# A change to a kernel

A Trainium2 kernel in raw Bass for eight cores. Each change is traced through the code before it is run; then its result is given, and at the end why.

## The inputs

From the reference program:

~~~python
kernel_name = 'mk_decoder_preln_d1_seqx_r4_3db0e2'
~~~

The reference program's inputs, by name, type and shape, before any split over the cores:

~~~text
x: float32 [8, 512, 512]
ctx_2048: float32 [8, 64, 512]
itok_BxS_0_1023: int32 [8, 512]
L0_attn_wq: float32 [512, 512]
L0_attn_wk: float32 [512, 256]
L0_attn_wv: float32 [512, 256]
L0_attn_wo: float32 [512, 512]
L0_xattn_W_kvc: float32 [512, 128]
L0_xattn_W_dq: float32 [512, 192]
L0_xattn_W_uq: float32 [192, 2048]
L0_xattn_W_qr: float32 [192, 1024]
L0_xattn_W_uk: float32 [128, 2048]
L0_xattn_W_kr: float32 [128, 64]
L0_xattn_W_uv: float32 [128, 2048]
L0_xattn_W_o: float32 [2048, 512]
L0_ffn_w_gate: float32 [2048, 512]
L0_ffn_w_up: float32 [2048, 512]
L0_ffn_w_down: float32 [512, 2048]
~~~

## The kernel

This version passes the check below. Parts that the changes do not touch are left out, as marked.

~~~python
from contextlib import ExitStack
import concourse.bass as bass
from concourse import mybir
P = 128
F32 = mybir.dt.float32
F32R = mybir.dt.float32r
BF16 = mybir.dt.bfloat16
F8 = mybir.dt.float8e4
I32 = mybir.dt.int32
ALU = mybir.AluOpType
ACT = mybir.ActivationFunctionType
AX = mybir.AxisListType
NCORES = 8
S, D = 512, 512
NT, KC = S // P, D // P
# ... lines 16 to 19 left out
F = 2048
FC, FG = F // P, F // 512
EPS = 1e-5
NEG = -1e30
MAGIC = 12582912.0
SELF_SCALE = float(HD) ** -0.5
X_SCALE = float(P + R) ** -0.5
C512 = float(D) ** -0.5
C2048 = float(F) ** -0.5
STACKED = 6 * 16
MAX_JOBS = [(8 * (n // 16) + 2 * (n % 4), n % 16 // 4, 2 + 2 * (n % 3)) for n in range(32)]
BESIDE = [("none",), ("values", 2, 0), ("values", 2, 1), ("values", 3, 0), ("values", 3, 1), ("none",), ("outputs", 0),
          ("none",), ("outputs", 1), ("none",), ("outputs", 2), ("none",), ("outputs", 3), ("none",), ("none",), ("none",),
          ("none",), ("outputs", 4), ("none",), ("outputs", 5), ("none",), ("outputs", 6), ("none",), ("outputs", 7),
          ("none",), ("none",), ("none",), ("none",), ("none",), ("none",), ("none",), ("none",)]
SIGNS_BESIDE = [13, 16, 24, 27]
SUMS_BESIDE = [15, 18, 26, 29]
MAXIMA_AT = 2
WEIGHED = [6, 0, 6, 0]
TOTAL_BANK = [0, 0, 5]
FRONT_BANK = [7, 6, 0, 7]
GATE_BANK = [1, 3, 1, 3]
UP_BANK = [[2, 4, 5, 6], [2, 4, 5, 6], [2, 0, 6, 2], [2, 0, 6, 7]]
HIDDEN_BANK = [[4, 5, 6, 7], [4, 5, 6, 7], [4, 5, 6, 7], [2, 3, 4, 5]]
DOWN_T_BANK = [[2, 3], [2, 3], [0, 6], [0, 6]]
DOWN_BANK = [1, 0, 1, 7]
SEMAPHORES = """
x_in0 x_in1 x_in2 x_in3 in_ident in_ctx in_wk in_wq in_wv in_rope in_wuk in_wuqT in_wuv in_wox0 in_wox1 in_wox2 in_wox3
# ... lines 48 to 54 stand in the diff
xt_lo low_half high_half hid_sum hid_diff had2_ps f2sc f2round f2int
f2int_tail f2intT_ps f2intT f2intT_tail down_ps y dve_step pool_step
""".split()
def block_kernel(nc, x, seg, ctxT, wq, wk, wv, wo, wkvc, wdq, wuqT, wqr, wuk, wkr2, wkrs2, wuv, wox,
                 gateT, upT, downT, had, rope_self, rope_cross, krope, iota, ident, out):
    ctx = ExitStack()
    with ctx:
        base, end = 16512, 229344
        at_byte = [base]
        def room(size):
            start = at_byte[0]
            at_byte[0] += (size + 31) // 32 * 32
            assert at_byte[0] <= end, at_byte[0] - end
            return start
        def place(name, shape, dt, offset=None):
            size = {F32: 4, F32R: 4, I32: 4, BF16: 2, F8: 1}[dt]
            for n in shape[1:]:
                size *= n
            return nc.alloc_sbuf_tensor_at(name, shape, dt, offset=room(size) if offset is None else offset)
        A_W = room(16384)
        wq_sb = place("wq_sb", [P, KC, D], F32, A_W)
        wk_sb = place("wk_sb", [P, KC, G * HD], F32, A_W + 8192)
        wv_sb = place("wv_sb", [P, KC, G * HD], F32, A_W + 12288)
        wo_sb = place("wo_sb", [P, KC, D], F32, A_W)
        wqr0 = place("wqr0", [QH, H * R], F32, A_W + 8192)
        wqr1 = place("wqr1", [QH, H * R], F32, A_W + 12288)
        A_ROT = room(16384)
        rot = place("rot", [P, 4, S], F32, A_ROT)
# ... lines 83 to 85 left out
        A_ROPE = room(4096)
        rope_sb = place("rope_sb", [P, 2, S], F32, A_ROPE)
        wdq_sb = place("wdq_sb", [P, KC, QC], F32, A_ROPE)
        ident_f = place("ident_f", [P, P], F32)
        ident_b = place("ident_b", [P, P], BF16)
        ones = place("ones", [P, P], F32)
        iota_sb = place("iota_sb", [P, LK], F32)
        maskt = place("maskt", [P, NT, LK], F32)
        mask_lo = place("mask_lo", [P, LK], F32)
        xcur = place("xcur", [P, NT, D], F32)
        seg_i = place("seg_i", [P, NT], I32)
        seg_f = place("seg_f", [P, NT], F32)
        seg_8 = place("seg_8", [P, NT], F32)
        stats = place("stats", [P, 12, 6], F32)
        mv = place("mv", [P, 12, 2], F32)
        vare = place("vare", [P, 12], F32)
        rstd = place("rstd", [P, 12], F32)
        mhalf = place("mhalf", [P, 1], F32)
        negmax = place("negmax", [P, NT, H], F32)
        negsplit = place("negsplit", [P, 2, NT, H], F32R)
        xmax = place("xmax", [P, NT, H], F32)
        xsum = place("xsum", [P, NT, H], F32)
        xrec = place("xrec", [P, NT, H], F32)
        fs = place("fs", [P, NT, 8], F32)
        f2s = place("f2s", [P, NT, 8], F32)
        gmax = place("gmax", [P, NT, FG], F32)
        wabs = place("wabs", [P, 3, 4], F32)
# ... lines 113 to 118 stand in the diff
        A_AK = room(8192)
        ak0 = place("ak0", [QH, H * LK], F32, A_AK)
        ak1 = place("ak1", [QH, H * LK], F32, A_AK + 4096)
        kd = place("kd", [P, 2, P], F32)
        A_ST = room(32768)
        wst = place("wst", [P, KC * F], F32, A_ST)
        gate_w = place("gate_w", [P, KC, F], F8)
        A_UP = room(8192)
        up_w = place("up_w", [P, KC, F], F8, A_UP)
        qs = place("qs", [P, H, S], F32R, A_Q)
        ks = place("ks", [P, G, S], F32R, A_K)
        vw = place("vw", [P, NT, G * HD], F32, A_V)
        pt = [place(f"pt{n}", [P, 1024], F32, A_P + 4096 * n if n < 4 else A_W + 8192 + 4096 * (n - 4)) for n in range(6)]
        parts1 = place("parts1", [P, 4, S], F32R, A_VP + 7168)
        psum = place("psum", [P, 2, 1024], F32, A_ROT + 8192)
        xT = place("xT", [P, KC, S], F32, A_XT)
        xq_hi = place("xq_hi", [P, KC, S], F32R, A_UP)
        xq_lo = place("xq_lo", [P, KC, S], F32R, A_AK)
        wq_hi = place("wq_hi", [P, KC, D], F32R, A_ST + 16384)
        wq_lo = place("wq_lo", [P, KC, D], F32R, A_ST + 24576)
        aT = place("aT", [P, KC, S], F32, A_XT)
        xn = place("xn", [P, 2, D], F32, A_XN)
        rows = place("rows", [H, S], F32R, A_XN)
        rcp = place("rcp", [P, S], F32, A_XN + 2048)
        vp = place("vp", [P, HP, D], F32, A_VP)
        ctxT_sb = place("ctxT_sb", [P, KC, LK], F32, A_VP)
        wkvc_sb = place("wkvc_sb", [P, KC, KVC], F32, A_VP + 1024)
# ... lines 146 to 179 left out
        fv2 = place("fv2", [P, F], F32, A_Q)
        f2q = place("f2q", [P, 2, F], BF16, A_VP)
        f2qT = place("f2qT", [P, FC, P], BF16, A_Q + 28672)
        ps = ctx.enter_context(nc.psum_tensor("ps", [P, 8, 512], F32))
        sems = {n: ctx.enter_context(nc.semaphore(n)) for n in SEMAPHORES}
        ternary_w = (gate_w, up_w, down_w)
# ... lines 186 to 197 left out
        def _(sp):
# ... lines 199 to 201 left out
            def load_ffn(n, quarters=range(4)):
                w = (gateT, upT, downT)[n].rearrange("(c p) n -> p c n", p=P)
                to = wst[:, :].rearrange("p (c n) -> p c n", n=w.shape[2])
                for quarter in quarters:
                    if n:
                        sp.wait_ge(sems["ternary"], 4 * n + quarter - 3)
                    c = slice(w.shape[1] // 4 * quarter, w.shape[1] // 4 * (quarter + 1))
                    load(f"in_ffn{quarter}", (to[:, c, :], w[:, c, :]))
# ... lines 210 to 273 left out
        def _(pe):
# ... lines 275 to 294 left out
            def project_keys(odd, half):
                pe.wait_ge(sems["xt"], 2 * half + 2)
                pe.wait_ge(sems["in_wk"], 16)
                q = slice(256 * half, 256 * half + 256)
# ... lines 299 to 304 left out
            def project(j):
                pe.wait_ge(sems["xq_lo"], 2)
                pe.wait_ge(sems["wq_lo" if j == 1 else "wq_lo2"], 1)
                for odd in range(2):
                    b = 2 + 2 * j + odd
                    take(b)
                    cols = slice((2 * j - 2 + odd) * P, (2 * j - 1 + odd) * P)
                    for c in range(KC):
                        mm = three_products(ps[:, b, :], wq_hi[:, c, cols], wq_lo[:, c, cols], xq_hi[:, c, :], xq_lo[:, c, :],
# ... lines 314 to 360 left out
            def sum_weights(n):
                pe.wait_ge(sems["wabs"], 4 * n + 4)
                b = TOTAL_BANK[n]
                take(b)
                pe.matmul(ps[:, b, 0:4], ones[:, :], wabs[:, n, :], start=True, stop=True).then_inc(sems["wtot_ps"], 1)
                reader[b] = ("wtot", n + 1)
# ... lines 367 to 412 left out
            def denominators(c, part=0, parts=1):
# ... lines 414 to 418 left out
                for strip in range(4):
                    cols = slice(512 * (strip % 2), 512 * (strip % 2) + 512)
                    p = pt[(8 * c + 2 * part + 2 + strip // 2) % 6][:, cols] if part else psum[:, strip // 2, cols]
# ... lines 422 to 452 left out
            def rope_queries(half):
# ... lines 454 to 456 left out
                for p in range(HP):
# ... lines 458 to 460 left out
                    q = slice(256 * half, 256 * half + 256)
                    cols = slice(p * P, (p + 1) * P)
                    for k in range(2):
                        mm = three_products(ps[:, b, 0:256], wqr_hi[k][:, cols], wqr_lo[k][:, cols], qc[k][:, q],
# ... lines 465 to 467 left out
            def cross_scores(t):
                pe.wait_ge(sems["ak_lo"], 2)
                q = slice(t * P, t * P + P)
                ql = slice((t % 2) * P, (t % 2) * P + P)
                for hb in range(2):
                    b = 4 + 2 * (t % 2) + hb
                    take(b)
                    cols = slice(512 * hb, 512 * hb + 512)
                    for k in range(2):
                        three_products(ps[:, b, :], qc[k][:, q], qc_lo[k][:, q], ak_hi[k][:, cols], ak_lo[k][:, cols], k == 0)
# ... lines 478 to 563 left out
            def ffn_down(t):
                if t == 0:
                    pe.wait_ge(sems["ternary"], 12)
# ... lines 567 to 601 left out
            for n in range(32):
# ... lines 603 to 608 left out
                elif work == "outputs":
                    values_to_outputs(which[0], which[0] % 2)
                elif n >= 28:
# ... lines 612 to 614 left out
            sum_weights(0)
# ... lines 616 to 618 left out
            scores(0)
            scores(1)
            for j in range(0, 2 * H, 2):
                if j + 2 == H:
                    pe.wait_ge(sems["rows_in"], 64)
                if j + 2 < 2 * H:
                    scores(j + 2)
                    scores(j + 3)
                if j == MAXIMA_AT:
                    maxima_to_rows(1)
                weigh(j // 8, j % 8 // 2)
                if j and j % 8 == 0:
                    denominators(j // 8 - 1)
                if j >= 2 * H - 4:
                    if j == 2 * H - 4:
                        denominators(KC - 1, 0, 3)
                    denominators(KC - 1, (j - 2 * H + 6) // 2, 3)
            pe.wait_ge(sems["in_wo"], 16)
            pe.wait_ge(sems["at"], KC - 1)
            for t in range(2):
                project_out(t, range(KC - 1))
            pe.wait_ge(sems["at"], KC)
            for t in range(2):
                project_out(t, (KC - 1,))
            for t in range(2, NT):
                project_out(t, range(KC))
            transposes_of_xn(4, 4)
# ... lines 646 to 657 stand in the diff
            rope_queries(1)
# ... lines 659 to 669 stand in the diff
            pe.wait_ge(sems["in_had"], 16)
            ffn_rotate(0)
            transposes_of_xn(9, FRONT_BANK[1])
            cross_out(3, range(4))
            pe.wait_ge(sems["ident_b"], 1)
            ffn_integers(0)
            ffn_rotate(1)
            cross_out(3, range(4, HP))
            pe.wait_ge(sems["ternary"], 8)
            for t in range(NT + 3):
                if t < NT:
                    ffn_gate_up(t, (0, 1))
                if t + 1 < NT:
                    ffn_integers(t + 1)
                if t + 2 < NT:
                    transposes_of_xn(8 + t + 2, FRONT_BANK[t + 2])
                if t < NT:
                    ffn_gate_up(t, (2, 3))
                if 2 <= t < NT + 2:
                    ffn_hidden_rotate(t - 2)
                if t + 2 < NT:
                    ffn_rotate(t + 2)
                if t >= 3:
                    ffn_down_transposes(t - 3, (1,) if t < NT + 2 else (0, 1))
                    ffn_down(t - 3)
        @block.scalar
        def _(act):
            def copy_out(name, k, to, b, cols=512):
                act.wait_ge(sems[name + "_ps"], k)
                act.copy(to, ps[0:to.shape[0], b, 0:cols]).then_inc(sems[name], 1)
            def evacuate_xt(n, b, to):
                act.wait_ge(sems["xt_ps"], n + 1)
                act.copy(to, ps[:, b, :].rearrange("p (c q) -> p c q", c=KC)).then_inc(sems["xt"], 1)
            def high_parts(j):
                act.wait_ge(sems["rope_c"], 2 * j + 2)
                if j == 2:
                    act.wait_ge(sems["stack0"], STACKED)
                for odd in range(2):
                    act.copy((parts1 if j == 1 else parts)[:, odd, :], rot[:, 2 * odd, :]).then_inc(sems["rope_h"], 1)
            def signs(n, quarter):
                act.wait_ge(sems[f"in_ffn{quarter}"], 16 * (n + 1))
                cols = slice(F * quarter, F * (quarter + 1))
                w = ternary_w[n][:, :, :].rearrange("p c n -> p (c n)")[:, cols]
                act.activation(w, wst[:, cols], ACT.Sign, saturate=False).then_inc(sems["signs"], 1)
            def sums(n, quarter):
                act.wait_ge(sems["signs"], 4 * n + quarter + 1)
# ... lines 716 to 724 stand in the diff
            def maxima(hg):
                act.wait_ge(sems["nmt_ps"], hg + 1)
                if hg:
                    act.wait_ge(sems["rows_in"], 32)
                act.copy(rows[:, :], ps[0:H, 0, :]).then_inc(sems["nmt"], 1)
            def exponentials(j):
                act.wait_ge(sems["st_ps"], j + 1)
                if j >= 6:
                    act.wait_ge(sems["pv"], (j - 6) // 2 + 1)
                    act.wait_ge(sems["high_sum" if j % 2 else "low_sum"], (j - 6) // 4 + 1)
                b0 = 2 + 2 * (j % 2)
                act.activation(pt[j % 6][:, :], ps[:, b0:b0 + 2, :].rearrange("p b q -> p (b q)"), ACT.Exp,
                               scale=SELF_SCALE).then_inc(sems["probs"], 1)
            def cross_exp(t):
                act.wait_ge(sems["centred"], t + 1)
                e = ex[:, t % 2, :, :].rearrange("p h k -> p (h k)")
                act.activation(e, e, ACT.Exp, scale=X_SCALE).then_inc(sems["xexp"], 1)
            def cross_evacuate(t):
                for hb in range(2):
                    act.wait_ge(sems["pt_ps"], 2 * t + hb + 1)
                    if t > 1:
                        act.wait_ge(sems["xo_ps"], t - 1)
                    act.copy(ptx[t % 2][:, 4 * hb:4 * hb + 4, :].rearrange("p c q -> p (c q)"), ps[:, hb, :]
                             ).then_inc(sems["ptx"], 1)
            def ffn_xt(t):
                if t:
                    act.wait_ge(sems["had_ps"], t)
                evacuate_xt(8 + t, FRONT_BANK[t], xT3[:, :, :])
            def ffn_round(t):
                act.wait_ge(sems["fsc"], t + 1)
                act.activation(fv[:, :], ps[:, FRONT_BANK[t], :], ACT.Copy, bias=MAGIC, scale=fs[:, t, 2:3]
# ... lines 756 to 759 left out
                act.activation(fq[:, :], fv[:, :], ACT.Copy, bias=-MAGIC).then_inc(sems["fint"], 1)
# ... lines 761 to 775 left out
            def ffn_round2(t):
                act.wait_ge(sems["f2sc"], t + 1)
                for half in range(2):
# ... lines 779 to 781 left out
                    cols = slice(1024 * half, 1024 * half + 1024)
                    act.activation(fv2[:, cols], ps[:, b0:b0 + 2, :].rearrange("p b q -> p (b q)"), ACT.Copy, bias=MAGIC,
                                   scale=f2s[:, t, 2:3]).then_inc(sems["f2round"], 1)
            def ffn_integers2(t):
                for half in range(2) if t < 2 else (1,):
                    cols = slice(1024 * half, 1024 * half + 1024)
# ... lines 788 to 790 left out
                    act.activation(f2q[:, t % 2, cols], fv2[:, cols], ACT.Copy, bias=-MAGIC).then_inc(sems["f2int"], 1)
# ... lines 792 to 800 left out
            for t in range(NT):
                q = slice(t * P, (t + 1) * P)
# ... lines 803 to 806 left out
            for half in range(2):
                cols = slice(256 * half, 256 * half + 256)
                act.copy(wq_hi[:, :, cols], wq_sb[:, :, cols]).then_inc(sems["wq_hi"], 1)
# ... lines 810 to 812 left out
            for half in range(2):
                copy_out("kT", half + 1, kT[:, 8 * half:8 * half + 8, :].rearrange("p h k -> p (h k)"), half)
            for half in range(2):
                for m in range(2):
                    copy_out("ak", 2 * half + m + 1, (ak0, ak1)[m][:, 512 * half:512 * half + 512], m)
                if half:
                    high_parts(2)
                copy_out("vT", half + 1, vT[:, 8 * half:8 * half + 8, :].rearrange("p h k -> p (h k)"), half)
            values(0)
            values(1)
            for n in range(32):
                work, *which = BESIDE[n]
                if work == "values" and which[1] == 1:
                    values(which[0])
                elif work == "outputs":
                    p = which[0]
                    if p == 0:
                        act.wait_ge(sems["kd"], 4)
                        act.wait_ge(sems["stack1"], STACKED)
                    copy_out("vo", p + 1, vp[:, p, :], p % 2)
                if n == 21:
                    maxima(0)
                elif n in SIGNS_BESIDE:
                    signs(0, SIGNS_BESIDE.index(n))
                elif n in SUMS_BESIDE:
                    sums(0, SUMS_BESIDE.index(n))
            for j in range(2 * H):
# ... lines 840 to 851 stand in the diff
                if half:
# ... lines 853 to 876 stand in the diff
            ffn_round(0)
            ffn_intT(0)
            ffn_round(1)
# ... lines 880 to 885 stand in the diff
                    ffn_intT(t + 1)
                if t + 2 < NT:
# ... lines 888 to 893 stand in the diff
                    ffn_int2T(t - 3)
                if 2 <= t < NT + 2:
                    ffn_round2(t - 2)
        @block.vector
        def _(dve):
            steps = [0]
            def step(ins):
                steps[0] += 1
                ins.then_inc(sems["dve_step"], 1)
            def settle():
                dve.wait_ge(sems["dve_step"], steps[0])
            def ln_stats(n, src):
                step(dve.bn_stats(stats[:, n, :], src))
                settle()
                dve.bn_aggr(mv[:, n, :], stats[:, n, :]).then_inc(sems["mv"], 1)
            def ln_normalise(n, src):
                dve.wait_ge(sems["rstd"], n + 1)
                if n > 1:
                    dve.wait_ge(sems["xt_ps"], n - 1)
                dve.tensor_scalar(xn[:, n % 2, :], src, mv[:, n, 0:1], rstd[:, n:n + 1], ALU.subtract, ALU.mult
                                  ).then_inc(sems["xn"], 1)
            def context_keys():
                dve.wait_ge(sems["kr_ps"], 1)
                for n in range(2):
                    for v in range(2):
                        last = dve.tensor_tensor(ktmp[:, 2 * v + n, :], ps[:, 1, n * LK:(n + 1) * LK],
                                                 krope_sb[:, 2 * v + n, :], ALU.mult)
                last.then_inc(sems["kr"], 1)
                dve.wait_ge(sems["kr"], 1)
                dve.wait_ge(sems["kd_zero"], 1)
                for v in range(2):
                    for u in range(2):
                        q = slice(64 * u, 64 * u + 64)
                        dve.tensor_tensor(kd[q, v, q], ktmp[q, 2 * v, :], ktmp[q, 2 * v + 1, :], ALU.add
                                          ).then_inc(sems["kd"], 1)
            def thresholds(n):
                dve.wait_ge(sems["wtot_ps"], n + 1)
                dve.tensor_reduce(wsum[:, n:n + 1], ps[:, TOTAL_BANK[n], 0:4], AX.X, ALU.add).then_inc(sems["wtot"], 1)
# ... lines 932 to 944 stand in the diff
                for v in (0, 2, 1, 3):
                    dve.wait_ge(sems["proj"], 2 * j + v % 2 + 1)
                    dve.tensor_tensor(rot[:, v, :], ps[:, 2 + 2 * j + v % 2, :], rope_sb[:, (v + v // 2) % 2, :],
                                      ALU.mult).then_inc(sems["rope_m"], 1)
            def combine(j):
                dve.wait_ge(sems["rope_m"], 4 * j + 4)
                dve.tensor_tensor(rot[:, 0, :], rot[:, 0, :], rot[:, 1, :], ALU.subtract).then_inc(sems["rope_c"], 1)
                dve.tensor_tensor(rot[:, 2, :], rot[:, 2, :], rot[:, 3, :], ALU.add).then_inc(sems["rope_c"], 1)
            def low_parts(j):
                to = parts1 if j == 1 else parts
                for odd in range(2):
                    dve.wait_ge(sems["rope_h"], 2 * j + odd + 1)
                    dve.tensor_tensor(to[:, 2 + odd, :], rot[:, 2 * odd, :], to[:, odd, :].bitcast(F32),
                                      ALU.subtract).then_inc(sems["rope_l"], 1)
            def maximum(n):
                h, t, b0 = MAX_JOBS[n]
                dve.wait_ge(sems["smax_ps"], n + 1)
                dve.tensor_reduce(negmax[:, t, h:h + 2], ps[:, b0:b0 + 2, :], AX.X, ALU.max, negate=True
                                  ).then_inc(sems["smax"], 1)
            def split_maxima(hg):
                dve.wait_ge(sems["smax"], 16 * (hg + 1))
                m = negmax[:, :, 8 * hg:8 * hg + 8]
                step(dve.tensor_copy(negsplit[:, hg, :, 0:8], m))
                settle()
                dve.tensor_tensor(negsplit[:, hg, :, 8:16], m, negsplit[:, hg, :, 0:8].bitcast(F32), ALU.subtract
                                  ).then_inc(sems["nms"], 1)
            def sum_probabilities(n):
                first, second = (pt[(4 * n + m) % 6][:, :] for m in (1, 3))
                total = psum[:, 1, :]
                if n % 2:
                    dve.wait_ge(sems["probs"], 4 * n + 2)
                    dve.wait_ge(sems["high_sum"], n)
                    step(dve.tensor_tensor(total, total, first, ALU.add))
                    dve.wait_ge(sems["probs"], 4 * n + 4)
                    settle()
                    dve.tensor_tensor(total, total, second, ALU.add).then_inc(sems["high_sum"], 1)
# ... lines 981 to 986 left out
                dve.tensor_tensor(total, first, second, ALU.add).then_inc(sems["high_sum"], 1)
            def normalise_heads(c):
# ... lines 989 to 993 left out
                step(dve.reciprocal(rcp[:, :], ps[:, b + 1, :]))
                settle()
                dve.tensor_tensor(aT[:, c, :], ps[:, b, :], rcp[:, :], ALU.mult).then_inc(sems["at"], 1)
            def rotate_queries(half):
# ... lines 998 to 1001 left out
                for p in range(HP):
                    m = HP * half + p
                    dve.wait_ge(sems["xr_ps"], m + 1)
                    q = slice(256 * half, 256 * half + 256)
                    dve.tensor_tensor(xc[:, p, :], ps[:, m % 4, 0:256], ropex_sb[:, 0, q], ALU.mult)
                    dve.tensor_tensor(xs[:, p, :], ps[:, m % 4, 0:256], ropex_sb[:, 1, q], ALU.mult
                                      ).then_inc(sems["xcs"], 1)
            def latent_low(half):
                for m in range(2):
                    dve.wait_ge(sems["qc"], 2 * half + m + 1)
                    q = slice(256 * half, 256 * half + 256)
# ... lines 1013 to 1022 left out
            def mask_and_centre(t):
# ... lines 1024 to 1030 left out
                dve.tensor_tensor(e, ps[:, b0:b0 + 2, :].rearrange("p b (h k) -> p (b h) k", k=LK),
                                  maskt[:, t:t + 1, :].broadcast_to([P, H, LK]), ALU.add).then_inc(sems["masked"], 1)
                dve.wait_ge(sems["masked"], t + 1)
                step(dve.tensor_reduce(xmax[:, t, :], e, AX.X, ALU.max))
# ... lines 1035 to 1037 left out
            def denominators(t):
                dve.wait_ge(sems["xexp"], t + 1)
                step(dve.tensor_reduce(xsum[:, t, :], ex[:, t % 2, :, :], AX.X, ALU.add))
                settle()
                dve.reciprocal(xrec[:, t, :], xsum[:, t, :]).then_inc(sems["xden"], 1)
            def residual2(t):
                dve.wait_ge(sems["xo_ps"], t + 1)
                dve.tensor_tensor(xcur[:, t, :], ps[:, 2 + t % 2, :], xcur[:, t, :], ALU.add).then_inc(sems["x2"], 1)
# ... lines 1046 to 1050 left out
            def ffn_scales(t):
                dve.wait_ge(sems["had_ps"], t + 1)
                step(dve.tensor_reduce(fs[:, t, 0:1], ps[:, FRONT_BANK[t], :], AX.X, ALU.max, apply_absolute_value=True))
                settle()
                step(dve.tensor_scalar(fs[:, t, 1:2], fs[:, t, 0:1], C512, EPS, ALU.mult, ALU.max))
                settle()
                step(dve.reciprocal(fs[:, t, 4:5], fs[:, t, 1:2]))
                for w in range(2):
                    step(dve.tensor_scalar(fs[:, t, 5 + w:6 + w], fs[:, t, 1:2], wsc[:, w:w + 1], 1.0 / 127.0,
                                           ALU.mult, ALU.mult))
                settle()
                dve.tensor_scalar(fs[:, t, 2:3], fs[:, t, 4:5], 127.0 * C512, None, ALU.mult).then_inc(sems["fsc"], 1)
                if t:
                    dve.wait_ge(sems["fintT_ps"], t)
                dve.tensor_scalar(gdiag[:, :], ident_f[:, :], fs[:, t, 5:6], None, ALU.mult).then_inc(sems["gdiag"], 1)
            def ffn_xt_low(t):
                dve.wait_ge(sems["xt"], 8 + t + 1)
                dve.tensor_tensor(xT3_lo[:, :, :].rearrange("p c q -> p (c q)"), ps[:, FRONT_BANK[t], :],
                                  xT3[:, :, :].bitcast(F32).rearrange("p c q -> p (c q)"), ALU.subtract
                                  ).then_inc(sems["xt_lo"], 1)
            def scaled_gate(t, g):
                n = FG * t + g
                dve.wait_ge(sems["gate_ps"], n + 1)
                if n > 1:
                    dve.wait_ge(sems["silu"], n - 1)
                dve.tensor_tensor(sg[:, n % 2, :].rearrange("p (u q) -> p u q", u=4),
                                  ps[:, GATE_BANK[g], :].rearrange("p (u q) -> p u q", u=4),
                                  gsc[:, t % 2:t % 2 + 1, :].broadcast_to([P, 4, P]), ALU.mult).then_inc(sems["sg"], 1)
            def hidden(t, g):
                n = FG * t + g
                dve.wait_ge(sems["silu"], n + 1)
# ... lines 1082 to 1087 stand in the diff
                if level == 0:
                    dve.wait_ge(sems["hid"], FG * t + FG)
                else:
                    settle()
                src, dst = (hid[t % 3], hid_b[t % 2]) if level % 2 == 0 else (hid_b[t % 2], hid[t % 3])
                a, b = (w[:, FC // 2:FC, :].rearrange("p (r u m) q -> p r u (m q)", u=2, m=1 << level) for w in (src, dst))
                step(dve.tensor_tensor(b[:, :, 0, :], a[:, :, 0, :], a[:, :, 1, :], ALU.add))
                last = dve.tensor_tensor(b[:, :, 1, :], a[:, :, 0, :], a[:, :, 1, :], ALU.subtract)
                if level == 2:
                    last.then_inc(sems["high_half"], 1)
                else:
                    step(last)
            def hidden_sums(t):
                dve.wait_ge(sems["low_half"], t + 1)
                dve.wait_ge(sems["high_half"], t + 1)
                a = hid_b[t % 2]
                dve.tensor_tensor(hid[t % 3][:, 0:FC // 2, :], a[:, 0:FC // 2, :], a[:, FC // 2:FC, :], ALU.add
                                  ).then_inc(sems["hid_sum"], 1)
            def ffn_maxima2(t):
                for g in range(FG):
                    dve.wait_ge(sems["had2_ps"], FG * t + g + 1)
                    step(dve.tensor_reduce(gmax[:, t, g:g + 1], ps[:, HIDDEN_BANK[t][g], :], AX.X, ALU.max,
                                           apply_absolute_value=True))
            def ffn_scales2(t):
                settle()
                step(dve.tensor_reduce(f2s[:, t, 0:1], gmax[:, t, :], AX.X, ALU.max))
                settle()
                step(dve.tensor_scalar(f2s[:, t, 3:4], f2s[:, t, 0:1], fs[:, t, 6:7], C2048, ALU.mult, ALU.mult))
                settle()
                step(dve.tensor_scalar(f2s[:, t, 1:2], f2s[:, t, 3:4], EPS, None, ALU.max))
                settle()
                step(dve.reciprocal(f2s[:, t, 4:5], f2s[:, t, 1:2]))
                step(dve.tensor_scalar(f2s[:, t, 5:6], f2s[:, t, 1:2], wsc[:, 2:3], 1.0 / 127.0, ALU.mult, ALU.mult))
                settle()
                dve.tensor_scalar(f2s[:, t, 2:3], f2s[:, t, 4:5], fs[:, t, 6:7], 127.0 * C2048, ALU.mult, ALU.mult
                                  ).then_inc(sems["f2sc"], 1)
            def ffn_integers2(t):
                dve.wait_ge(sems["f2round"], 2 * t + 1)
                dve.wait_ge(sems["f2intT_ps"], 2 * t - 2)
                dve.tensor_scalar(f2q[:, t % 2, 0:1024], fv2[:, 0:1024], MAGIC, None, ALU.subtract
# ... lines 1128 to 1133 left out
            def ffn_out(t):
                dve.wait_ge(sems["down_ps"], t + 1)
                dve.scalar_tensor_tensor(xcur[:, t, :], ps[:, DOWN_BANK[t], :], f2s[:, t, 5:6], xcur[:, t, :],
                                         ALU.mult, ALU.add).then_inc(sems["y"], 1)
# ... lines 1138 to 1143 left out
            for half in range(2):
                q = slice(256 * half, 256 * half + 256)
# ... lines 1146 to 1153 left out
            combine(0)
            low_parts(0)
            rotate(1)
            combine(1)
            low_parts(1)
            context_keys()
            rotate(2)
            for n in range(32):
                maximum(n)
                if n % 16 == 15:
                    split_maxima(n // 16)
            thresholds(0)
            ternary(0, 0)
            ternary(0, 1)
            for n in range(2 * KC - 1):
                sum_probabilities(n)
                if n in (0, 3):
                    ternary(0, 2 + n // 3)
                if n and n % 2 == 0:
                    normalise_heads(n // 2 - 1)
            normalise_heads(KC - 1)
            for t in range(NT):
                dve.wait_ge(sems["wo_ps"], t + 1)
                dve.tensor_tensor(xcur[:, t, :], ps[:, t + 2, :], xcur[:, t, :], ALU.add).then_inc(sems["x1"], 1)
                dve.wait_ge(sems["x1"], t + 1)
                ln_stats(4 + t, xcur[:, t, :])
                if t:
# ... lines 1181 to 1204 stand in the diff
            ffn_ln(0)
            residual2(1)
# ... lines 1207 to 1221 stand in the diff
            for t in range(NT + 3):
                if t < NT:
                    scaled_gate(t, 0)
                    if t == 0:
                        ffn_ln(3)
                    scaled_gate(t, 1)
# ... lines 1228 to 1235 stand in the diff
                if t < NT:
                    scaled_gate(t, 2)
                if 1 <= t <= NT:
# ... lines 1239 to 1246 stand in the diff
                    high_level(t - 1, 2)
                if t + 2 < NT:
                    ffn_scales(t + 2)
                if t < NT:
                    hidden(t, 3)
                if t in (2, 4):
                    ffn_maxima2(t - 2)
                    ffn_scales2(t - 2)
                if 1 <= t <= NT:
                    hidden_sums(t - 1)
                if t in (3, 5):
                    ffn_maxima2(t - 2)
                    ffn_scales2(t - 2)
                if t >= 5:
                    ffn_int2T(t - 3)
                if 4 <= t < NT + 2:
                    ffn_integers2(t - 2)
                if t >= 3:
                    ffn_out(t - 3)
        @block.gpsimd
        def _(pool):
            steps = [0]
            def step(ins):
                steps[0] += 1
                ins.then_inc(sems["pool_step"], 1)
            def settle():
                pool.wait_ge(sems["pool_step"], steps[0])
            def rsqrt(n):
                pool.wait_ge(sems["mv"], n + 1)
                step(pool.tensor_scalar(vare[:, n:n + 1], mv[:, n, 1:2], EPS, None, ALU.add))
                settle()
# ... lines 1278 to 1283 stand in the diff
            pool.wait_ge(sems["wq_hi"], 2)
            pool.tensor_tensor(wq_lo[:, :, 256:512], wq_sb[:, :, 256:512], wq_hi[:, :, 256:512].bitcast(F32), ALU.subtract
                               ).then_inc(sems["wq_lo2"], 1)
            pool.wait_ge(sems["in_seg"], 16)
            pool.wait_ge(sems["in_iota"], 16)
            step(pool.tensor_copy(seg_f[:, :], seg_i[:, :]))
            settle()
            step(pool.tensor_scalar(seg_8[:, :], seg_f[:, :], -8.0, None, ALU.add))
            settle()
            for t in range(NT):
                pool.tensor_scalar(maskt[:, t, :], iota_sb[:, :], seg_f[:, t:t + 1], NEG, ALU.is_gt, ALU.mult)
                step(pool.tensor_scalar(mask_lo[:, :], iota_sb[:, :], seg_8[:, t:t + 1], NEG, ALU.is_lt, ALU.mult))
                settle()
                last = pool.tensor_tensor(maskt[:, t, :], maskt[:, t, :], mask_lo[:, :], ALU.add)
                if t < NT - 1:
                    step(last)
                    settle()
            last.then_inc(sems["maskt"], 1)
            pool.wait_ge(sems["maskt"], 1)
            pool.memset(ks[96:98, :, :].bitcast(F32), 1.0).then_inc(sems["ks_ones"], 1)
            pool.wait_ge(sems["ks_ones"], 1)
            pool.wait_ge(sems["rope_m"], 12)
            pool.tensor_tensor(rot[:, 0, :], rot[:, 0, :], rot[:, 1, :], ALU.subtract).then_inc(sems["rope_c"], 1)
            pool.tensor_tensor(rot[:, 2, :], rot[:, 2, :], rot[:, 3, :], ALU.add).then_inc(sems["rope_c"], 1)
            for odd in range(2):
                pool.wait_ge(sems["rope_h"], 5 + odd)
                pool.tensor_tensor(parts[:, 2 + odd, :], rot[:, 2 * odd, :], parts[:, odd, :].bitcast(F32),
# ... lines 1311 to 1313 left out
            def sum_probabilities(n):
                first, second = (pt[(4 * n + m) % 6][:, :] for m in (0, 2))
                total = psum[:, 0, :]
                if n % 2:
                    pool.wait_ge(sems["probs"], 4 * n + 1)
                    pool.wait_ge(sems["low_sum"], n)
                    step(pool.tensor_tensor(total, total, first, ALU.add))
                    pool.wait_ge(sems["probs"], 4 * n + 3)
                    settle()
                    pool.tensor_tensor(total, total, second, ALU.add).then_inc(sems["low_sum"], 1)
# ... lines 1324 to 1329 left out
                pool.tensor_tensor(total, first, second, ALU.add).then_inc(sems["low_sum"], 1)
# ... lines 1331 to 1343 left out
            def normalise(t):
                pool.wait_ge(sems["xden"], t + 1)
                e = ex[:, t % 2, :, :]
                pool.tensor_tensor(e, e, xrec[:, t, :].unsqueeze(2).broadcast_to([P, H, LK]), ALU.mult
# ... lines 1348 to 1353 left out
            def low_half(t):
                pool.wait_ge(sems["hid"], FG * t + 2)
                for level in range(3):
# ... lines 1357 to 1361 left out
                    step(pool.tensor_tensor(b[:, :, 0, :], a[:, :, 0, :], a[:, :, 1, :], ALU.add))
# ... lines 1363 to 1365 left out
                    else:
                        step(last)
# ... lines 1368 to 1423 left out
~~~

## The check

Each version is built for the chip and then run in the instruction-level simulator with its race detector on. The run must end, and the outputs must be finite and agree with the reference within bounds. A version can fail by a data race, a semaphore race, a deadlock, NaN or inf, wrong values, a read of memory that it has not written, or a refusal by the build. The simulator fills memory that was never written with NaN and refuses most reads of bytes that still belong to an earlier tile.

## Change 1, to the kernel above

~~~diff
--- before.py
+++ after.py
@@ -48,7 +48,7 @@
 in_iota in_seg in_wo in_wdq in_wqr in_rope_x in_had in_ffn0 in_ffn1 in_ffn2 in_ffn3 stack0 stack1 stack2 rows_in store
 const_ones xq_hi xq_lo wq_hi wq_lo wq_lo2 kd_zero ident_b mv rstd xn xt_ps xt proj v_ps vw rope_m rope_c rope_h rope_l
 kv_ps kv kr_ps kr kd kT_ps kT vT_ps vT ak_ps ak vo_ps vo
-signs wabs wtot_ps wtot ternary
+signs magic wabs wtot_ps wtot scaled ternary
 smax_ps smax nms nmt_ps nmt st_ps probs low_sum high_sum pv den at wo_ps x1
 dq_ps qc qc_lo wqr_hi wqr_lo ak_hi ak_lo vp_hi vp_lo xr_ps xcs sc_ps masked centred xexp xden xprob pt_ps ptx ptx_lo xo_ps x2 maskt ks_ones
 had_ps fsc gdiag fround fint fintT_ps fintT gate_ps up_ps sg silu hid
@@ -113,6 +113,8 @@
         wsum = place("wsum", [P, 3], F32)
         wsc = place("wsc", [P, 3], F32)
         wthr = place("wthr", [P, 3], F32)
+        winv = place("winv", [P, 3], F32)
+        unmagic = place("unmagic", [P, 1], F32)
         kvT = place("kvT", [P, LK], F32)
         A_Q, A_K, A_V, A_P, A_XT, A_XN = (room(n) for n in (32768, 16384, 4096, 16384, 8192, 4096))
         A_VP = room(16384)
@@ -646,12 +648,12 @@
             transposes_of_xn(5, 5)
             pe.wait_ge(sems["in_wdq"], 16)
             latent_queries(0)
+            sum_weights(1)
             transposes_of_xn(6, 4)
             transposes_of_xn(7, 5)
             pe.wait_ge(sems["in_wqr"], 32)
             rope_queries(0)
             latent_queries(1)
-            sum_weights(1)
             pe.wait_ge(sems["kd"], 4)
             cross_scores(0)
             cross_scores(1)
@@ -659,11 +661,11 @@
             cross_scores(2)
             cross_transposes(0)
             cross_scores(3)
+            sum_weights(2)
             cross_transposes(1)
             cross_out(0)
             cross_out(1)
             cross_transposes(2)
-            sum_weights(2)
             cross_transposes(3)
             transposes_of_xn(8, FRONT_BANK[0])
             cross_out(2)
@@ -716,9 +718,20 @@
                 cols = slice(F * quarter, F * (quarter + 1))
                 act.activation(wst[:, cols], wst[:, cols], ACT.Abs, accum_out=wabs[:, n, quarter:quarter + 1]
                                ).then_inc(sems["wabs"], 1)
-            def signs_and_sums(n, quarter):
-                signs(n, quarter)
-                sums(n, quarter)
+            def magnitudes(n, quarter):
+                act.wait_ge(sems[f"in_ffn{quarter}"], 16 * (n + 1))
+                cols = slice(F * quarter, F * (quarter + 1))
+                w = ternary_w[n][:, :, :].rearrange("p c n -> p (c n)")[:, cols]
+                act.activation(w, wst[:, cols], ACT.Abs, saturate=False, accum_out=wabs[:, n, quarter:quarter + 1]
+                               ).then_inc(sems["wabs"], 1)
+            def rounded_signs(n, quarter):
+                act.wait_ge(sems["scaled"], 4 * n + quarter - 3)
+                act.wait_ge(sems["wabs"], 4 * n + quarter + 1)
+                if n == 1 and quarter == 0:
+                    act.wait_ge(sems["magic"], 1)
+                cols = slice(F * quarter, F * (quarter + 1))
+                w = ternary_w[n][:, :, :].rearrange("p c n -> p (c n)")[:, cols]
+                act.activation(w, wst[:, cols], ACT.Sign, bias=unmagic[:, :], saturate=False).then_inc(sems["ternary"], 1)
             def values(t):
                 act.wait_ge(sems["v_ps"], t + 1)
                 act.copy(vw[:, t, :], ps[:, t % 2, 0:G * HD]).then_inc(sems["vw"], 1)
@@ -840,12 +853,13 @@
                 exponentials(j)
                 if j == MAXIMA_AT + 3:
                     maxima(1)
-            signs_and_sums(1, 0)
-            signs_and_sums(1, 1)
+            magnitudes(1, 0)
+            magnitudes(1, 1)
             act.wait_ge(sems["in_wqr"], 32)
             for m in range(2):
                 act.copy(wqr_hi[m][:, :], (wqr0, wqr1)[m][:, :]).then_inc(sems["wqr_hi"], 1)
-            signs_and_sums(1, 2)
+            magnitudes(1, 2)
+            magnitudes(1, 3)
             for half in range(2):
                 for t in (2 * half, 2 * half + 1):
                     evacuate_xt(4 + t, 4 + t % 2, xT[:, :, t * P:(t + 1) * P])
@@ -853,24 +867,27 @@
                     act.wait_ge(sems["wo_ps"], NT)
                     for m in range(2):
                         act.copy(ak_hi[m][:, :], (ak0, ak1)[m][:, :]).then_inc(sems["ak_hi"], 1)
-                    signs_and_sums(1, 3)
                 for m in range(2):
                     act.wait_ge(sems["dq_ps"], 2 * half + m + 1)
                     act.copy(qc[m][:, 256 * half:256 * half + 256], ps[0:QH, 6 + m, 0:256]).then_inc(sems["qc"], 1)
             for p in range(HP):
+                if p % 2 == 0:
+                    rounded_signs(1, p // 2)
                 act.copy(vp_hi[:, p, :], vp[:, p, :]).then_inc(sems["vp_hi"], 1)
             act.wait_ge(sems["den"], KC)
-            signs_and_sums(2, 0)
+            magnitudes(2, 0)
             cross_exp(0)
-            signs_and_sums(2, 1)
+            magnitudes(2, 1)
             cross_exp(1)
-            signs_and_sums(2, 2)
+            magnitudes(2, 2)
+            magnitudes(2, 3)
             cross_evacuate(0)
             cross_evacuate(1)
             cross_exp(2)
-            signs_and_sums(2, 3)
             cross_exp(3)
+            rounded_signs(2, 0)
             cross_evacuate(2)
+            rounded_signs(2, 1)
             cross_evacuate(3)
             ffn_xt(0)
             ffn_xt(1)
@@ -880,6 +897,8 @@
             for t in range(NT + 3):
                 if t < NT:
                     ffn_silu(t, (0, 1))
+                if t == 0:
+                    rounded_signs(2, 2)
                 if t >= 3:
                     ffn_integers2(t - 3)
                 if t + 1 < NT:
@@ -888,6 +907,8 @@
                     ffn_xt(t + 2)
                 if t < NT:
                     ffn_silu(t, (2, 3))
+                if t == 0:
+                    rounded_signs(2, 3)
                 if t + 2 < NT:
                     ffn_round(t + 2)
                 if t >= 3:
@@ -932,13 +953,21 @@
                 dve.wait_ge(sems["wtot"], n + 1)
                 step(dve.tensor_scalar(wsc[:, n:n + 1], wsum[:, n:n + 1], 1.0 / (F * D), EPS, ALU.mult, ALU.max))
                 settle()
-                step(dve.tensor_scalar(wthr[:, n:n + 1], wsc[:, n:n + 1], 0.5, None, ALU.mult))
+                if n:
+                    step(dve.reciprocal(winv[:, n:n + 1], wsc[:, n:n + 1]))
+                else:
+                    step(dve.tensor_scalar(wthr[:, n:n + 1], wsc[:, n:n + 1], 0.5, None, ALU.mult))
                 settle()
             def ternary(n, quarter):
                 cols = slice(F * quarter, F * (quarter + 1))
                 w = ternary_w[n][:, :, :].rearrange("p c n -> p (c n)")[:, cols]
                 dve.scalar_tensor_tensor(w, wst[:, cols], wthr[:, n:n + 1], w, ALU.is_gt, ALU.mult, saturate=False
                                          ).then_inc(sems["ternary"], 1)
+            def scaled(n, quarter):
+                cols = slice(F * quarter, F * (quarter + 1))
+                dve.wait_ge(sems["wabs"], 4 * n + 4)
+                dve.tensor_scalar(wst[:, cols], wst[:, cols], winv[:, n:n + 1], MAGIC, ALU.mult, ALU.add
+                                  ).then_inc(sems["scaled"], 1)
             def rotate(j):
                 if j:
                     dve.wait_ge(sems["rope_l"], 2 * j)
@@ -1082,6 +1111,8 @@
                 dve.wait_ge(sems["up_ps"], n + 1)
                 if t > 2 and g == 0:
                     dve.wait_ge(sems["had2_ps"], FG * (t - 2))
+                elif t == 2 and g == 0:
+                    dve.wait_ge(sems["ternary"], 12)
                 dve.tensor_tensor(hid[t % 3][:, 4 * g:4 * g + 4, :].rearrange("p u q -> p (u q)"), sgate[:, n % 2, :],
                                   ps[:, UP_BANK[t][g], :], ALU.mult).then_inc(sems["hid"], 1)
             def high_level(t, level):
@@ -1181,24 +1212,25 @@
                     ln_normalise(4 + t - 1, xcur[:, t - 1, :])
             ln_normalise(7, xcur[:, 3, :])
             latent_low(0)
+            thresholds(1)
+            for quarter in range(4):
+                scaled(1, quarter)
             rotate_queries(0)
             latent_low(1)
-            thresholds(1)
-            for quarter in range(2):
-                ternary(1, quarter)
             mask_and_centre(0)
-            ternary(1, 2)
             rotate_queries(1)
             denominators(0)
             mask_and_centre(1)
             denominators(1)
-            ternary(1, 3)
             cross_low(0)
             mask_and_centre(2)
             cross_low(1)
             mask_and_centre(3)
+            thresholds(2)
+            scaled(2, 0)
             denominators(2)
             denominators(3)
+            scaled(2, 1)
             residual2(0)
             ffn_stats(0)
             cross_low(2)
@@ -1207,15 +1239,14 @@
             ffn_stats(1)
             cross_low(3)
             ffn_ln(1)
+            scaled(2, 2)
             ffn_xt_low(0)
-            thresholds(2)
-            ternary(2, 0)
             residual2(2)
             ffn_stats(2)
             ffn_scales(0)
             ffn_xt_low(1)
             ffn_ln(2)
-            ternary(2, 1)
+            scaled(2, 3)
             ffn_scales(1)
             residual2(3)
             ffn_stats(3)
@@ -1228,8 +1259,6 @@
                 if 1 <= t <= NT:
                     high_level(t - 1, 0)
                 if t < NT:
-                    if t == 0:
-                        ternary(2, 3)
                     hidden(t, 0)
                 if t + 2 < NT:
                     ffn_xt_low(t + 2)
@@ -1239,8 +1268,6 @@
                     high_level(t - 1, 1)
                 if t < NT:
                     hidden(t, 1)
-                    if t == 0:
-                        ternary(2, 2)
                     scaled_gate(t, 3)
                     hidden(t, 2)
                 if 1 <= t <= NT:
@@ -1278,6 +1305,7 @@
                 pool.tensor_tensor(rstd[:, n:n + 1], vare[:, n:n + 1], mhalf[:, :], ALU.pow).then_inc(sems["rstd"], 1)
             pool.memset(ones[:, :], 1.0).then_inc(sems["const_ones"], 1)
             step(pool.memset(mhalf[:, :], -0.5))
+            pool.memset(unmagic[:, :], -MAGIC).then_inc(sems["magic"], 1)
             pool.memset(kd[:, :, :], 0.0).then_inc(sems["kd_zero"], 1)
             for t in range(NT):
                 rsqrt(t)
~~~

### Trace

1. Hunks in order.
 - Semaphores: `magic` and `scaled` are added.
 - SBUF: `winv` [P,3] and `unmagic` [P,1], 32 bytes each after rounding.
 - PE: `sum_weights(1)` (bank 0) moves before `transposes_of_xn(6, 4)`. `sum_weights(2)` (bank 5) moves before `cross_transposes(1)`.
 - ACT: `signs_and_sums` is replaced by `magnitudes` and `rounded_signs`, touching `wst`, `up_w`, `down_w`, `wabs` and `ternary`. Their calls are redistributed.
 - DVE: `thresholds` makes `winv` for n = 1, 2. `scaled` rewrites `wst` in place. `hidden` gains a wait at t = 2. Calls are moved.
 - Pool: memset of `unmagic`, incrementing `magic`.

2. Arithmetic. `scaled` gives w·winv + 12582912. That sum lies where fp32 has spacing 1, so w/scale is rounded to an integer. `rounded_signs` evaluates Sign(x − MAGIC), with the bias exactly representable. |w|/scale below 0.5 gives 0 and above it gives ±1, the decision the old `is_gt` 0.5·scale threshold made. Only exact ties or last-bit neighbours could differ. The values agree.

3. Does storing Abs in fp8 damage the sum in `wabs`? The destination w is scratch, later overwritten by Sign. The Trainium skill's page on ScalarE activation tables says the accumulator adds the fp32 results, and `wabs` is F32. Weights of ordinary size do not overflow fp8. The sum stays sound. Whether a builder check objects to the fp8 output beside the accumulator is not shown.

4. Operands. `unmagic[:, :]` is a [P,1] SBUF bias. It is written by Pool with `.then_inc(sems["magic"], 1)`, and ACT waits for `magic` 1 at n = 1, quarter 0, before any other use. `winv` is written by `step(dve.reciprocal(...))` after a settle on `wsc`, with another settle before `scaled`. `tensor_scalar` with one pointer scalar and one immediate is already used in this kernel. Input and output are the same pattern, so no partial overlap arises in a 2-port mode.

5. `wst` through one quarter, n = 1, quarter 0.
 - The load waits for `ternary` 4+0−3 = 1, from DVE `ternary(0, 0)`.
 - ACT `magnitudes(1, 0)` waits for `in_ffn0` 32 and reads.
 - DVE `scaled(1, 0)` waits for `wabs` 8, so all four reads are complete, and writes, giving `scaled` 1.
 - ACT waits for `scaled` 4+0−3 = 1 and `wabs` 5, reads, and gives `ternary` 5.
 - The n = 2 load waits for `ternary` 8+0−3 = 5.
 Last case, n = 2, quarter 3: `scaled` 8, `wabs` 12, `ternary` 12. Every access is ordered, including the two writes to the ternary buffer.

6. `ternary` now has two incrementing engines. Can 5 come from ACT before DVE has made 4? ACT needs `scaled` 1, which DVE issues after `ternary(0, 3)`. It also needs `wabs` 8, which needs the quarter 3 load gated on `ternary` 4. The increments are therefore ordered. Quarters are in order 0..3 on both passes, so each load releases the proper quarter. The old order with quarter 3 before quarter 2 is gone.

7. Loop count in `if p % 2 == 0: rounded_signs(1, p // 2)`. `outputs` runs 0..7 and HP pairs are those eight, so p = 0, 2, 4, 6 gives quarters 0..3. All four are emitted.

8. Deadlock around `sum_weights(1)`. PE waits for `wabs` 8. ACT now issues `magnitudes(1, 3)` before `evacuate_xt(4, ...)`, so nothing on ACT before it depends on this PE point. Its load needs `ternary` 4, made during `sum_probabilities(3)`. DVE reaches `thresholds(1)` after `latent_low(0)`, which needs `qc` 2, from `latent_queries(0)` before the sum. `ln_normalise(7)` needs `xt_ps` 6, made by transposes 4 and 5. SP's queue order is left out, so a load held behind something later cannot be excluded by a line.

9. Bank 0. `sum_weights(1)` takes it and leaves reader `("wtot", 2)`. The next printed user of bank 0 is `rope_queries(0)`, whose taking lines are left out. DVE performs `thresholds(1)` before `rotate_queries(0)`, so a wait there can be met. Pairs later in that call need `xcs`, which follows `scaled(1, *)` on DVE; those wait only on `wabs` 8. ACT reaches `rounded_signs(1, 0)` after the second `qc` copies, whose producers do not need it. No cycle.

10. Deadlock around `sum_weights(2)`. It waits for `wabs` 12 and takes bank 5, last read by `mask_and_centre(2)`. DVE does `cross_low(0)`, then `mask_and_centre(2)`, so `masked` 3 arrives without `cross_transposes(1)`. ACT issues `magnitudes(2, 3)` after `cross_exp(1)` and before `cross_evacuate(0)`; its loads need `ternary` 8, already incremented by ACT. PE does not wait for `thresholds(2)`, so it goes on to `cross_transposes(1)`, which lets DVE `cross_low(1)` finish and reach `thresholds(2)`. This closes. The next printed user of bank 5 is `UP_BANK[0]`, well after `wtot` 3.

11. Tail of ACT. `rounded_signs(2, 0)` needs `scaled` 5, issued after `mask_and_centre(3)`, whose scores PE has made. `scaled(2, 1)` follows `denominators(3)`, which needs `xexp` 4, and ACT did `cross_exp(3)` before. `cross_evacuate(2)` needs transposes fed by `denominators(2)`, after `scaled(2, 0)`. `scaled(2, 2)` and `scaled(2, 3)` precede the FFN loop on DVE, while ACT waits for them only at t = 0. PE `ffn_down(0)` waits for `ternary` 12 at t = 3. No cycle.

12. Early writes of the ternary buffers. `up_w` shares `xq_hi`, whose reads are in the projections, long before quarter 3 moves up. `down_w` quarter 3 is now written earlier, but still behind `act.wait_ge(sems["den"], KC)` and after quarters 0..2. Its placement is left out.

13. Reuse of `wst` by FFN buffers. DVE formerly read `wst` last; now ACT does, at t = 0. The added wait `elif t == 2 and g == 0: dve.wait_ge(sems["ternary"], 12)` covers the third `hid` buffer. Could `hid_b[1]` lie there too, written at t = 2 by `high_level(1, 0)` before that wait? Its place is left out. In any layout, `hid` at t = 1 needs `silu` 5 and up, which ACT issues after `rounded_signs(2, 3)`, and ScalarE is strict FIFO. Whether the detector accepts that is not settled by a printed line. `hid[0]` and `hid[1]` are likewise unseen.

14. Removed waits. `signs` now reaches only 4, and its printed waiter `sums` is called only with n = 0. `wthr` is used only for n = 0. `wsc[:, 2:3]` is made before `ffn_scales2(0)`.

15. Weighing. No printed line shows a fault. The riskiest new access is ACT's late read of `wst` against the FFN buffers that reuse it, closed for `hid[2]` by the `ternary` 12 wait. The remaining doubt is in unseen placements and SP order. The forecast is a pass.

Verdict before the run: it passes the check (chance of passing: 77 in 100).

### Result

The version passed the check. It also gave the right result on a Trainium2 chip.

## Why change 1 passed

A near version deadlocked:

~~~text
DeadlockException: Deadlock detected!
simulate(): machine quiescent with 27 timeline(s) still parked — deadlock:
  core 0 I-1393: parked on SemWait { wait: SyncWait { sync_type: semaphore, id: 223, ant_name: Some("xt_lo"), wait_mode: sem_ge_imm, wait_value: Some(1), wait_reg: None }, receive_overhead_ns: 12 }
  core 0 I-2629: parked on SemWait { wait: SyncWait { sync_type: semaphore, id: 171, ant_name: Some("scaled"), wait_mode: sem_ge_imm, wait_value: Some(8), wait_reg: None }, receive_overhead_ns: 4 }
[cut]
~~~

From that version to this one:

~~~diff
--- before.py
+++ after.py
@@ -890,6 +890,4 @@
             rounded_signs(2, 1)
             cross_evacuate(3)
-            rounded_signs(2, 2)
-            rounded_signs(2, 3)
             ffn_xt(0)
             ffn_xt(1)
@@ -900,4 +898,6 @@
                 if t < NT:
                     ffn_silu(t, (0, 1))
+                if t == 0:
+                    rounded_signs(2, 2)
                 if t >= 3:
                     ffn_integers2(t - 3)
@@ -908,4 +908,6 @@
                 if t < NT:
                     ffn_silu(t, (2, 3))
+                if t == 0:
+                    rounded_signs(2, 3)
                 if t + 2 < NT:
                     ffn_round(t + 2)
~~~

The narrowest place is the crossing of waits between ACT and DVE. `rounded_signs(2, 3)` waits for `scaled` 4·2 + 3 − 3 = 8. DVE issues `scaled(2, 3)` only after `ffn_xt_low(0)`, `ffn_scales(0)` and `ffn_xt_low(1)`. `ffn_xt_low(0)` waits for `xt` 9, which ACT makes in `ffn_xt(0)`.

The near version put both late `rounded_signs` calls before `ffn_xt(0)`. `rounded_signs(2, 2)` could pass, because `scaled(2, 2)` precedes `ffn_xt_low(0)`. `rounded_signs(2, 3)` could not. ACT stood at `scaled` 8, as the message prints, so `xt` 9 never came, DVE never reached `scaled(2, 3)`, and `xt_lo` 1 was never given. The other printed wait, `xt_lo` 1, is likely PE in its rotation, whose lines are left out. DVE's own wait is not in the printed part of the message.

In this version `if t == 0: rounded_signs(2, 3)` stands after `ffn_xt(0)`, `ffn_xt(1)` and `ffn_round(1)`. The last waits for `fsc` 2 from `ffn_scales(1)`, which DVE issues after `scaled(2, 3)`, so that `scaled` increment no longer depends on anything behind ACT's wait. The rule comes from the code's waits and from the message: an in-order engine must not wait for an increment whose producer needs that engine's later work.

The trace in hindsight. The forecast was right. Step 11 decided it: "`scaled(2, 2)` and `scaled(2, 3)` precede the FFN loop on DVE, while ACT waits for them only at t = 0". It did not spell out the `xt` 9 dependency that broke the near version.

Step 6's "It also needs `wabs` 8" is true only through DVE and is wrong if read as a wait of ACT: `rounded_signs(1, 0)` waits for `wabs` 5, and 8 is the wait of DVE's `scaled(1, 0)`. The ordering it claims still holds through `scaled` 1.

Step 8 says `ternary` 4 is "made during `sum_probabilities(3)`"; `ternary(0, 3)` is issued after that call.

Steps 8, 9, 12 and 13 rested partly on left-out lines. The result settles those doubts for the checker, and step 3's about the builder.

To carry over. When work moves between two in-order engines that feed each other, take each new wait and list what its producer must pass first. Place the wait after every instruction of its own engine that this list needs.
